# A change to a kernel

A Trainium2 kernel in raw Bass. Each change is traced through the code before it is run; then its result is given, and at the end why.

## The inputs

The reference program's inputs, by name, type and shape:

~~~text
x: float32 [4, 512, 1024]
ctx_4096: float32 [4, 64, 1024]
g_xattn: float32 [1]
g_ffn: float32 [1]
L0_xattn_Wq: float32 [1024, 1024]
L0_xattn_bq: float32 [1024]
L0_xattn_Wk: float32 [1024, 1024]
L0_xattn_bk: float32 [1024]
L0_ffn_weight: float32 [1024, 1024]
L0_ffn_bias: float32 [1024]
L0_ffn_gate_w: float32 [8, 1024]
L0_ffn_in_channel_scale: float32 [8, 1024]
L0_ffn_out_channel_scale: float32 [8, 1024]
~~~

## The kernel

This version passes the check below.

~~~python
import concourse.bass as bass
from concourse import mybir
from contextlib import ExitStack
class Steps:
    def __init__(self, eng, sem):
        self.eng, self.sem, self.count, self.loop = eng, sem, 0, 0
    def done(self, instruction):
        instruction.then_inc(self.sem, 1)
        self.count += 1
    def wait(self):
        self.eng.wait_ge(self.sem, self.loop + self.count)
def gated_cross_attention_and_routed_ffn(nc, x_rows, x_cols, ctx_rows, ctx_cols, g_xattn, g_ffn, wq_rows, bq_cols,
                                         wk_cols, bk_cols, w_cols, ffn_bias, gate_w, in_scale, out_scale, y_rows):
    f32, f32r = mybir.dt.float32, mybir.dt.float32r
    ALU, ACT, AX = mybir.AluOpType, mybir.ActivationFunctionType, mybir.AxisListType
    P = 128
    T, D = x_rows.shape
    NB, NC = ctx_rows.shape[0], ctx_rows.shape[1]
    E = gate_w.shape[0]
    CH = D // P
    NT = T // P
    TPB = NT // NB
    H = D // 2
    CW = D + E
    AW = CW // 3
    KW = P
    EPS = 1e-5
    SC = float(D) ** -0.5
    CTX = NB * NC
    LATER = (3, 4, 5, 6, 3, 5, 6, 5)
    GRP = 32
    ctx = ExitStack()
    with ctx:
        def sb(name, shape, dt=f32):
            return ctx.enter_context(nc.sbuf_tensor(name, shape, dt))
        def sem(name):
            return ctx.enter_context(nc.semaphore(name))
        wk_sb = sb("wk_sb", [P, CH * D])
        wq_sb = sb("wq_sb", [P, CH * D])
        ctxT = sb("ctxT", [P, CH, CTX])
        kT = sb("kT", [P, CH, CTX])
        kqg = sb("kqg", [P, NB * CH * KW])
        signT = sb("signT", [P, CH, D], f32r)
        w_stage = sb("w_stage", [P, 2, D])
        ctxs = sb("ctxs", [P, NB * CW], f32r)
        scales = sb("scales", [P, 2, D], f32r)
        x_sb = sb("x_sb", [P, 2, D])
        xT_sb = sb("xT_sb", [P, 2, CH, P])
        x1 = sb("x1", [P, 2, D])
        aT_hi = sb("aT_hi", [P, 2, CH, P], f32r)
        aT_lo = sb("aT_lo", [P, 2, CH, P], f32r)
        ident = sb("ident", [P, P])
        ones = sb("ones", [P, P])
        cbias = sb("cbias", [P, CTX])
        cacc = sb("cacc", [P, CTX])
        cgs = sb("cgs", [P, CTX // P, E])
        wq_mean = sb("wq_mean", [P, CH])
        nmean0 = sb("nmean0", [P, 1])
        ssq0 = sb("ssq0", [P, 1])
        eps_d = sb("eps_d", [P, 1])
        bqT = sb("bqT", [P, CH])
        bkT = sb("bkT", [P, CH])
        gates = sb("gates", [P, 2])
        tgates = sb("tgates", [P, 2])
        att_hi = sb("att_hi", [P, P], f32r)
        att_lo = sb("att_lo", [P, P], f32r)
        s_sb = sb("s_sb", [P, NC])
        e_sb = sb("e_sb", [P, NC])
        e2 = sb("e2", [P, 2, NC])
        route = sb("route", [P, 4, GRP])
        routeT = sb("routeT", [P, P], f32r)
        xgate = sb("xgate", [P, 2, E])
        logit = sb("logit", [P, E])
        eroute = sb("eroute", [P, E])
        hold = sb("hold", [P, 1])
        neg_half = sb("neg_half", [P, 1])
        st = sb("st", [P, 2, 6])
        mv0 = sb("mv0", [P, 2])
        mv1 = sb("mv1", [P, 2, 2])
        veps0 = sb("veps0", [P, 1])
        veps1 = sb("veps1", [P, 1])
        rstd0 = sb("rstd0", [P, 1])
        rstd1 = sb("rstd1", [P, 2])
        rfin = sb("rfin", [P, 2])
        nmax = sb("nmax", [P, 1])
        esum = sb("esum", [P, 1])
        erec = sb("erec", [P, 1])
        rmax = sb("rmax", [P, 1])
        rbias = sb("rbias", [P, 1])
        rsum = sb("rsum", [P, 1])
        rrec = sb("rrec", [P, 1])
        bank = [ctx.enter_context(nc.psum_tensor(f"bank{i}", [P, H], f32)) for i in range(8)]
        wk3 = wk_sb[:, :].rearrange("p (c d) -> p c d", c=CH)
        wq3 = wq_sb[:, :].rearrange("p (c d) -> p c d", c=CH)
        ctx_raw = wk_sb[:, 0:NB * CW].rearrange("p (b d) -> p b d", b=NB)
        scale_raw = wk_sb[:, NB * CW:NB * CW + 2 * D].rearrange("p (s d) -> p s d", s=2)
        bias_bc = wk_sb[:, NB * CW + 2 * D:NB * CW + 3 * D]
        junk = wk_sb[:, NB * CW + 3 * D:NB * CW + 3 * D + D // 2].bitcast(mybir.dt.bfloat16)
        x1b = wk_sb[:, 0:2 * D].rearrange("p (s d) -> p s d", s=2)
        a_sb = wk_sb[:, 2 * D:3 * D]
        os_sb = scale_raw
        y_sb = wq_sb[:, 0:2 * D].rearrange("p (s d) -> p s d", s=2)
        gw = x1[0:E, 1, :]
        w_raw = [buf[:, c, :] for buf in (w_stage, x1, w_stage, w_stage) for c in range(2)]
        kqg4 = kqg[:, :].rearrange("p (b c w) -> p b c w", b=NB, c=CH)
        gwT = kqg4[:, NB - 1, :, :]
        ctxs3 = ctxs[:, :].rearrange("p (b d) -> p b d", b=NB)
        gw_loaded = sem("gw_loaded")
        small_loaded = sem("small_loaded")
        ctxT_loaded = [sem(f"ctxT_loaded{c}") for c in range(CH)]
        wq_means = sem("wq_means")
        gwT_zero = sem("gwT_zero")
        kqb_made = sem("kqb_made")
        kqb_ready = sem("kqb_ready")
        ssq0_ready = sem("ssq0_ready")
        gates_copied = sem("gates_copied")
        wk_loaded = [sem(f"wk_loaded{c}") for c in range(CH)]
        wq_loaded = [sem(f"wq_loaded{c}") for c in range(CH)]
        ctx_loaded = [sem(f"ctx_loaded{i}") for i in range(2)]
        scale_loaded = sem("scale_loaded")
        bias_loaded = sem("bias_loaded")
        w_loaded = [sem(f"w_loaded{c}") for c in range(CH)]
        x_loaded = [sem(f"x_loaded{s}") for s in range(2)]
        xT_loaded = [sem(f"xT_loaded{s}") for s in range(2)]
        y_free = [sem(f"y_free{s}") for s in range(2)]
        consts = sem("consts")
        scale_zero = sem("scale_zero")
        gw_ready = sem("gw_ready")
        gwT_made = sem("gwT_made")
        gwT_ready = sem("gwT_ready")
        tanh_ready = sem("tanh_ready")
        k_made = sem("k_made")
        kT_act = sem("kT_act")
        kT_dve = sem("kT_dve")
        wq_centred = sem("wq_centred")
        kq_made = sem("kq_made")
        kq_act = sem("kq_act")
        kq_dve = sem("kq_dve")
        cacc_ready = sem("cacc_ready")
        cbias_made = sem("cbias_made")
        cbias_ready = sem("cbias_ready")
        cg_made = sem("cg_made")
        cg_ready = sem("cg_ready")
        ctx_hi = sem("ctx_hi")
        ctx_lo = sem("ctx_lo")
        scale_hi = sem("scale_hi")
        scale_lo = sem("scale_lo")
        sign_ready = sem("sign_ready")
        gb_ready = sem("gb_ready")
        act_steps = sem("act_steps")
        dve_steps = sem("dve_steps")
        pool_steps = sem("pool_steps")
        scores_made = sem("scores_made")
        rstd0_ready = sem("rstd0_ready")
        nmax_ready = sem("nmax_ready")
        exp_ready = sem("exp_ready")
        e2_ready = sem("e2_ready")
        attT_made = sem("attT_made")
        att_hi_ready = sem("att_hi_ready")
        att_lo_ready = sem("att_lo_ready")
        attended_made = sem("attended_made")
        x1_ready = sem("x1_ready")
        x1b_ready = sem("x1b_ready")
        veps1_ready = sem("veps1_ready")
        rstd1_ready = sem("rstd1_ready")
        rbias_ready = sem("rbias_ready")
        rexp_ready = sem("rexp_ready")
        route_ready = sem("route_ready")
        routeT_made = sem("routeT_made")
        route_hi = sem("route_hi")
        route_lo = sem("route_lo")
        is_made = sem("is_made")
        os_made = sem("os_made")
        os_ready = sem("os_ready")
        a_ready = sem("a_ready")
        aT_made = sem("aT_made")
        aT_hi_ready = sem("aT_hi_ready")
        aT_lo_ready = sem("aT_lo_ready")
        ffn_made = sem("ffn_made")
        scaled_ready = sem("scaled_ready")
        y_ready = sem("y_ready")
        last_y_ready = sem("last_y_ready")
        block = ctx.enter_context(nc.Block())
        def half(h):
            return slice(h * H, (h + 1) * H)
        def pairs(eng, steps, per_pair, iteration):
            with eng.Fori(0, (NT - 4) // 2) as i:
                if steps is not None:
                    start, steps.loop = steps.count, i * per_pair
                for c in range(2):
                    iteration(2 * i + (2 + c), c, (2 * i + (3 + c)) // TPB)
                if steps is not None:
                    assert steps.count - start == per_pair, steps.count - start
                    steps.loop, steps.count = 0, start + per_pair * ((NT - 4) // 2)
        @block.sync
        def _(sp):
            sp.dma_start(gw, gate_w).then_inc(gw_loaded, 16)
            for c in range(CH):
                sp.dma_start(ctxT[:, c, :], ctx_cols[:, c, :]).then_inc(ctxT_loaded[c], 16)
                sp.dma_start(wk3[:, c, :], wk_cols[c * P:(c + 1) * P, :]).then_inc(wk_loaded[c], 16)
            for c in range(CH):
                sp.dma_start(wq3[:, c, :], wq_rows[c * P:(c + 1) * P, :]).then_inc(wq_loaded[c], 16)
            def load(t, s):
                sp.dma_start(xT_sb[:, s, :, :], x_cols[bass.ds(t * P, P), :, :]).then_inc(xT_loaded[s], 16)
                sp.dma_start(x_sb[:, s, :], x_rows[bass.ds(t * P, P), :]).then_inc(x_loaded[s], 16)
            for t in range(2):
                load(t, t)
            def load_w(c):
                sp.dma_start(w_raw[c], w_cols[c * P:(c + 1) * P, :]).then_inc(w_loaded[c], 16)
            sp.wait_ge(gwT_made, 1)
            for c in range(4):
                load_w(c)
            for c in (4, 5):
                sp.wait_ge(sign_ready, c - 3)
                load_w(c)
            sp.wait_ge(k_made, CH)
            def load_context(b0):
                for d in range(2):
                    sp.dma_start(ctx_raw[d * NC:(d + 1) * NC, b0:b0 + 2, 0:D],
                                 ctx_rows[b0:b0 + 2].rearrange("b p d -> p b d")).then_inc(ctx_loaded[b0 // 2], 16)
            load_context(0)
            sp.wait_ge(scale_zero, 1)
            for g in range(4):
                for n, src in enumerate((in_scale, out_scale)):
                    sp.dma_start(scale_raw[g * GRP:g * GRP + E, n, :], src).then_inc(scale_loaded, 16)
            for c in (6, 7):
                sp.wait_ge(sign_ready, c - 1)
                load_w(c)
            load_context(2)
            sp.dma_start(bias_bc, ffn_bias.rearrange("(a n) -> a n", a=1).to_broadcast([P, D])).then_inc(bias_loaded, 16)
            def load_into_used(t, s):
                sp.wait_ge(scores_made, t - 1)
                sp.wait_ge(x1_ready, t - 1)
                load(t, s)
            def store(t, s):
                for h in range(2):
                    if isinstance(t, int) and 2 * t + h == 2 * NT - 1:
                        sp.wait_ge(last_y_ready, 1)
                    else:
                        sp.wait_ge(y_ready, 2 * t + (h + 1))
                    sp.dma_start(y_rows[bass.ds(t * P, P), half(h)], y_sb[:, s, half(h)]).then_inc(y_free[s], 16)
            load_into_used(2, 0)
            sp.wait_ge(kqb_made, CH)
            for s in range(2):
                sp.sem_inc(y_free[s], 16)
            load_into_used(3, 1)
            with sp.Fori(0, (NT - 4) // 2) as i:
                for c in range(2):
                    store(2 * i + c, c)
                    load_into_used(2 * i + (4 + c), c)
            for t in range(NT - 4, NT):
                store(t, t % 2)
            for s in range(2):
                sp.wait_ge(y_free[s], 32 * (NT // 2) + 16)
        @block.gpsimd
        def _(pool):
            steps = Steps(pool, pool_steps)
            steps.done(nc.gpsimd.memset(ident[:, :], 0.0))
            nc.gpsimd.memset(kqg4[:, :, :, NC + E:KW], 0.0)
            nc.gpsimd.memset(gwT[:, :, 0:NC], 0.0).then_inc(gwT_zero, 1)
            steps.wait()
            nc.gpsimd.affine_select(out=ident[:, :], in_=ident[:, :], compare_op=ALU.not_equal, fill=1.0, base=0,
                                    pattern=[[-1, P]], channel_multiplier=1).then_inc(consts, 1)
            nc.gpsimd.memset(ones[:, :], 1.0).then_inc(consts, 1)
            nc.gpsimd.memset(eps_d[:, :], EPS * D)
            nc.gpsimd.memset(neg_half[:, :], -0.5)
            nc.gpsimd.memset(route[:, :, :], 0.0).then_inc(consts, 1)
            pool.wait_ge(k_made, CH)
            nc.gpsimd.memset(scale_raw, 0.0).then_inc(scale_zero, 1)
            def x_rstd(t):
                pool.wait_ge(ssq0_ready, t + 1)
                steps.done(nc.gpsimd.tensor_tensor(veps0[:, :], ssq0[:, :], eps_d[:, :], ALU.add))
                steps.wait()
                nc.gpsimd.tensor_tensor(rstd0[:, :], veps0[:, :], neg_half[:, :], ALU.pow).then_inc(rstd0_ready, 1)
            def iteration(j, s, b=None, prev=True, cur=True, nxt=True):
                def add_up(h):
                    if h == 0:
                        pool.wait_ge(x1b_ready, j)
                    pool.wait_ge(scaled_ready, 2 * j + (h - 1))
                    nc.gpsimd.tensor_tensor(y_sb[:, 1 - s, half(h)], y_sb[:, 1 - s, half(h)],
                                            x1b[:, 1 - s, half(h)], ALU.add).then_inc(y_ready, 1)
                if prev:
                    add_up(0)
                    if cur:
                        add_up(1)
                if nxt and not (isinstance(j, int) and j + 2 >= NT):
                    x_rstd(j + 2)
                if nxt:
                    pool.wait_ge(veps1_ready, j + 2)
                    nc.gpsimd.tensor_tensor(rstd1[:, 1 - s:2 - s], veps1[:, :], neg_half[:, :], ALU.pow)\
                      .then_inc(rstd1_ready, 1)
                    if prev:
                        pool.wait_ge(y_ready, 2 * j)
                    nc.gpsimd.tensor_tensor(x1b[:, 1 - s, :], x1[:, 1 - s, :], bias_bc, ALU.add).then_inc(x1b_ready, 1)
            pool.wait_ge(consts, 3)
            x_rstd(0)
            pool.wait_ge(rstd0_ready, 1)
            pool.wait_ge(scale_hi, 1)
            for g in (1, 3):
                if g == 3:
                    pool.wait_ge(scale_lo, 1)
                rows = slice(g * GRP, (g + 1) * GRP)
                nc.gpsimd.tensor_tensor(scales[rows, :, :], scale_raw[rows, :, :], scales[rows, :, :].bitcast(f32),
                                        ALU.subtract).then_inc(scale_lo, 1)
            pool.wait_ge(scale_lo, 2)
            pool.wait_ge(gb_ready, 1)
            iteration(-1, 1, prev=False, cur=False)
            iteration(0, 0, prev=False)
            iteration(1, 1)
            pairs(pool, steps, 2, iteration)
            iteration(NT - 2, 0)
            iteration(NT - 1, 1, nxt=False)
            iteration(NT, 0, cur=False, nxt=False)
        @block.scalar
        def _(act):
            act.dma_start(bqT[:, :], bq_cols).then_inc(small_loaded, 16)
            act.dma_start(bkT[:, :], bk_cols).then_inc(small_loaded, 16)
            act.dma_start(gates[:, 0:1], g_xattn.rearrange("(a n) -> a n", a=1).to_broadcast([P, 1])).then_inc(small_loaded, 16)
            act.dma_start(gates[:, 1:2], g_ffn.rearrange("(a n) -> a n", a=1).to_broadcast([P, 1])).then_inc(small_loaded, 16)
            steps = Steps(act, act_steps)
            for c in range(CH):
                act.wait_ge(wq_loaded[c], 16)
                nc.scalar.activation(signT[:, c, :], wq3[:, c, :], ACT.Copy, scale=1.0 / D,
                                     accum_out=wq_mean[:, c:c + 1]).then_inc(wq_means, 1)
            act.wait_ge(small_loaded, 64)
            nc.scalar.activation(tgates[:, :], gates[:, :], ACT.Tanh).then_inc(tanh_ready, 1)
            def x_statistics(t, s, out):
                act.wait_ge(x_loaded[s], 16 * (t // 2) + 16)
                steps.done(nc.scalar.activation(out, x_sb[:, s, :], ACT.Copy, scale=-1.0 / D,
                                                accum_out=nmean0[:, 0:1]))
                steps.wait()
                nc.scalar.activation(out, x_sb[:, s, :], ACT.Square, bias=nmean0[:, 0:1],
                                     accum_out=ssq0[:, 0:1]).then_inc(ssq0_ready, 1)
            for c in range(0, CH, 2):
                act.wait_ge(k_made, c + 1)
                nc.scalar.activation(kT[:, c, :], bank[c][:, 0:CTX], ACT.Identity, bias=bkT[:, c:c + 1]).then_inc(kT_act, 1)
            for m in range(CTX // P):
                act.wait_ge(cg_made, m + 1)
                nc.scalar.activation(cgs[:, m, :], bank[m][:, NC:NC + E], ACT.Copy).then_inc(cg_ready, 1)
            act.wait_ge(wq_means, CH)
            x_statistics(0, 0, signT[:, 0, :])
            def context_high(b):
                act.wait_ge(ctx_loaded[b // 2], 32)
                nc.scalar.activation(ctxs3[:, b, :], ctx_raw[:, b, :], ACT.Copy).then_inc(ctx_hi, 1)
            def signs(chunks):
                for n in chunks:
                    act.wait_ge(w_loaded[n], 16)
                    nc.scalar.activation(signT[:, n, :], w_raw[n], ACT.Sign).then_inc(sign_ready, 1)
            def kq_out(m, first, made, ready):
                act.wait_ge(made, m + 1)
                src = bank[m if first == 0 else LATER[m]][:, 0:2 * NC].rearrange("p (b n) -> p b n", b=2)
                nc.scalar.activation(kqg4[:, first:first + 2, m, 0:NC], src, ACT.Copy).then_inc(ready, 1)
            act.wait_ge(ssq0_ready, 1)
            signs(range(0, 2))
            kq_out(0, 0, kq_made, kq_act)
            signs(range(2, 4))
            kq_out(2, 0, kq_made, kq_act)
            signs(range(4, 6))
            kq_out(4, 0, kq_made, kq_act)
            act.wait_ge(cbias_made, 1)
            nc.scalar.activation(cbias[:, :], bank[7][:, 0:CTX], ACT.Copy, scale=SC).then_inc(cbias_ready, 1)
            act.wait_ge(scale_loaded, 16 * 8)
            nc.scalar.activation(scales[:, :, :], scale_raw, ACT.Copy).then_inc(scale_hi, 1)
            kq_out(6, 0, kq_made, kq_act)
            act.wait_ge(gates_copied, 1)
            context_high(0)
            context_high(1)
            kq_out(0, 2, kqb_made, kqb_ready)
            context_high(2)
            def iteration(j, s, b=None, prev=True, cur=True, nxt=True, kqb=0):
                if cur:
                    act.wait_ge(routeT_made, j + 1)
                    nc.scalar.activation(routeT[:, :], bank[2][:, 0:P], ACT.Copy).then_inc(route_hi, 1)
                if nxt:
                    act.wait_ge(nmax_ready, j + 2)
                    nc.scalar.activation(e_sb[:, :], s_sb[:, :], ACT.Exp, bias=nmax[:, 0:1],
                                         accum_out=esum[:, 0:1]).then_inc(exp_ready, 1)
                if kqb == 2:
                    kq_out(5, 2, kqb_made, kqb_ready)
                if cur:
                    for h in range(2):
                        act.wait_ge(os_made, 2 * j + (h + 1))
                        nc.scalar.activation(os_sb[:, s, half(h)], bank[h][:, :], ACT.Copy).then_inc(os_ready, 1)
                if kqb == 1:
                    context_high(3)
                    kq_out(1, 2, kqb_made, kqb_ready)
                if nxt:
                    act.wait_ge(attT_made, j + 2)
                    nc.scalar.activation(att_hi[:, :], bank[7][:, 0:P], ACT.Copy).then_inc(att_hi_ready, 1)
                if kqb == 1:
                    x_statistics(1, 1, junk)
                    kq_out(2, 2, kqb_made, kqb_ready)
                    signs(range(6, CH))
                if kqb == 2:
                    kq_out(6, 2, kqb_made, kqb_ready)
                if cur:
                    for h in range(2):
                        act.wait_ge(aT_made, 2 * j + (h + 1))
                        nc.scalar.activation(aT_hi[:, s, h * CH // 2:(h + 1) * CH // 2, :],
                                             bank[3 + h][:, :].rearrange("p (c t) -> p c t", t=P), ACT.Copy)\
                          .then_inc(aT_hi_ready, 1)
                if kqb == 1:
                    for m in range(3, 5):
                        kq_out(m, 2, kqb_made, kqb_ready)
                if kqb == 2:
                    kq_out(7, 2, kqb_made, kqb_ready)
                if nxt and not (isinstance(j, int) and not 0 <= j < NT - 2):
                    x_statistics(j + 2, s, junk)
                if nxt:
                    act.wait_ge(rbias_ready, j + 2)
                    nc.scalar.activation(eroute[:, :], logit[:, :], ACT.Exp, bias=rbias[:, 0:1],
                                         scale=rstd1[:, 1 - s:2 - s], accum_out=rsum[:, 0:1]).then_inc(rexp_ready, 1)
            iteration(-1, 1, prev=False, cur=False, kqb=1)
            iteration(0, 0, prev=False, kqb=2)
            iteration(1, 1)
            pairs(act, steps, 2, iteration)
            iteration(NT - 2, 0)
            iteration(NT - 1, 1, nxt=False)
        @block.vector
        def _(dve):
            steps = Steps(dve, dve_steps)
            def mean_var(src, out):
                for h in range(2):
                    last = nc.vector.bn_stats(st[0:src.shape[0], h, :], src[:, half(h)])
                steps.done(last)
                steps.wait()
                nc.vector.memset(hold[:, :], 0.0)
                steps.done(nc.vector.bn_aggr(out, st[0:src.shape[0], :, :]))
                steps.wait()
            dve.wait_ge(gw_loaded, 16)
            mean_var(gw, mv0[0:E, :])
            nc.vector.tensor_scalar(gw, gw, mv0[0:E, 0:1], None, ALU.subtract).then_inc(gw_ready, 1)
            dve.wait_ge(gwT_zero, 1)
            dve.wait_ge(gwT_made, 1)
            turned = bank[7][:, 0:CH * E].rearrange("p (c e) -> p c e", e=E)
            for b in range(NB):
                last = nc.vector.tensor_copy(kqg4[:, b, :, NC:NC + E], turned)
            last.then_inc(gwT_ready, 1)
            for c in range(CH):
                dve.wait_ge(wq_means, c + 1)
                nc.vector.tensor_scalar(wq3[:, c, :], wq3[:, c, :], wq_mean[:, c:c + 1], None, ALU.subtract).then_inc(wq_centred, 1)
            dve.wait_ge(small_loaded, 64)
            for c in range(1, CH, 2):
                dve.wait_ge(k_made, c + 1)
                nc.vector.tensor_scalar(kT[:, c, :], bank[c][:, 0:CTX], bkT[:, c:c + 1], None, ALU.add).then_inc(kT_dve, 1)
            dve.wait_ge(kT_dve, CH // 2)
            dve.wait_ge(kT_act, CH // 2)
            for c in range(CH):
                if c == 0:
                    ins = nc.vector.tensor_scalar(cacc[:, :], kT[:, c, :], bqT[:, c:c + 1], None, ALU.mult)
                else:
                    ins = nc.vector.scalar_tensor_tensor(out=cacc[:, :], in0=kT[:, c, :], scalar=bqT[:, c:c + 1],
                                                         in1=cacc[:, :], op0=ALU.mult, op1=ALU.add)
                if c == CH - 1:
                    ins.then_inc(cacc_ready, 1)
                else:
                    steps.done(ins)
                    steps.wait()
            dve.wait_ge(cg_ready, CTX // P)
            for b in range(NB):
                rows = slice((b % 2) * NC, (b % 2 + 1) * NC)
                for d in range(2):
                    last = nc.vector.tensor_copy(ctx_raw[d * NC:(d + 1) * NC, b, D:CW], cgs[rows, b // 2, :])
            last.then_inc(gates_copied, 1)
            def context_low(b):
                dve.wait_ge(ctx_hi, b + 1)
                nc.vector.tensor_tensor(ctxs3[NC:P, b, :], ctx_raw[NC:P, b, :], ctxs3[NC:P, b, :].bitcast(f32),
                                        ALU.subtract).then_inc(ctx_lo, 1)
            def kq_out(m):
                dve.wait_ge(kq_made, m + 1)
                nc.vector.tensor_copy(kqg4[:, 0:2, m, 0:NC], bank[m][:, 0:2 * NC].rearrange("p (b n) -> p b n", b=2))\
                  .then_inc(kq_dve, 1)
            for m in range(1, CH, 2):
                kq_out(m)
            for b in range(2):
                context_low(b)
            def iteration(j, s, b=None, prev=True, cur=True, nxt=True, first=False):
                n = 1 - s
                def scale_output(h):
                    dve.wait_ge(ffn_made, 2 * j + (h - 1))
                    nc.vector.scalar_tensor_tensor(out=y_sb[:, n, half(h)], in0=bank[5 + h][:, :],
                                                   scalar=rfin[:, n:n + 1], in1=os_sb[:, n, half(h)],
                                                   op0=ALU.mult, op1=ALU.mult).then_inc(scaled_ready, 1)
                def low_half(h):
                    dve.wait_ge(aT_hi_ready, 2 * j + (h + 1))
                    chunks = slice(h * CH // 2, (h + 1) * CH // 2)
                    nc.vector.tensor_tensor(aT_lo[:, s, chunks, :], bank[3 + h][:, :].rearrange("p (c t) -> p c t", t=P),
                                            aT_hi[:, s, chunks, :].bitcast(f32), ALU.subtract).then_inc(aT_lo_ready, 1)
                if nxt:
                    dve.wait_ge(scores_made, j + 2)
                    dve.wait_ge(rstd0_ready, j + 2)
                    steps.done(nc.vector.scalar_tensor_tensor(
                        out=s_sb[:, :], in0=bank[7][:, 0:NC], scalar=rstd0[:, 0:1],
                        in1=cbias[:, bass.ds(b * NC, NC)], op0=ALU.mult, op1=ALU.add))
                    nc.vector.tensor_copy(xgate[:, n, :], bank[7][:, NC:NC + E])
                    steps.wait()
                    nc.vector.reduce_max(nmax[:, :], s_sb[:, :], AX.X, negate=True).then_inc(nmax_ready, 1)
                if cur:
                    dve.wait_ge(route_hi, j + 1)
                    nc.vector.tensor_tensor(routeT[NC:P, :], bank[2][NC:P, 0:P], routeT[NC:P, :].bitcast(f32),
                                            ALU.subtract).then_inc(route_lo, 1)
                if prev:
                    dve.wait_ge(y_free[n], 32 * ((j - 1) // 2) + 16)
                    scale_output(0)
                if nxt:
                    dve.wait_ge(exp_ready, j + 2)
                    steps.done(nc.vector.reciprocal(erec[:, :], esum[:, :]))
                    steps.wait()
                    nc.vector.tensor_scalar(e2[:, :, :], e_sb[:, :].unsqueeze(1).to_broadcast([P, 2, NC]),
                                            erec[:, 0:1], tgates[:, 0:1], ALU.mult, ALU.mult).then_inc(e2_ready, 1)
                if first:
                    context_low(2)
                if cur:
                    for h in range(2):
                        dve.wait_ge(is_made, 2 * j + (h + 1))
                        nc.vector.scalar_tensor_tensor(out=a_sb[:, half(h)], in0=x1[:, s, half(h)],
                                                       scalar=mv1[:, s, 0:1], in1=bank[3 + h][:, :],
                                                       op0=ALU.subtract, op1=ALU.mult).then_inc(a_ready, 1)
                if nxt:
                    dve.wait_ge(att_hi_ready, j + 2)
                    nc.vector.tensor_tensor(att_lo[:, :], bank[7][:, 0:P], att_hi[:, :].bitcast(f32),
                                            ALU.subtract).then_inc(att_lo_ready, 1)
                if prev:
                    scale_output(1)
                if prev and not cur:
                    dve.wait_ge(x1b_ready, j)
                    dve.wait_ge(scaled_ready, 2 * j)
                    nc.vector.tensor_tensor(y_sb[:, n, half(1)], y_sb[:, n, half(1)], x1b[:, n, half(1)],
                                            ALU.add).then_inc(last_y_ready, 1)
                if first:
                    context_low(3)
                    dve.wait_ge(bias_loaded, 16)
                    nc.vector.tensor_scalar(bias_bc, bias_bc, tgates[:, 1:2], None, ALU.mult).then_inc(gb_ready, 1)
                if cur:
                    low_half(0)
                    low_half(1)
                if nxt:
                    dve.wait_ge(attended_made, j + 2)
                    if not (isinstance(j, int) and j < 1):
                        dve.wait_ge(x1b_ready, j)
                    for i in range(3):
                        cols = slice(i * AW, min((i + 1) * AW, D))
                        last = nc.vector.tensor_tensor(x1[:, n, cols], x_sb[:, n, cols],
                                                       bank[i][:, 0:cols.stop - cols.start], ALU.add)
                    last.then_inc(x1_ready, 1)
                    steps.done(nc.vector.tensor_tensor(logit[:, :], xgate[:, n, :], bank[2][:, D - 2 * AW:AW], ALU.add))
                    dve.wait_ge(x1_ready, j + 2)
                    mean_var(x1[:, n, :], mv1[:, n, :])
                    nc.vector.tensor_scalar(veps1[:, :], mv1[:, n, 1:2], EPS, None, ALU.add).then_inc(veps1_ready, 1)
                    steps.wait()
                    steps.done(nc.vector.reduce_max(rmax[:, :], logit[:, :], AX.X, negate=True))
                    steps.wait()
                    dve.wait_ge(rstd1_ready, j + 2)
                    nc.vector.tensor_scalar(rbias[:, :], rmax[:, :], rstd1[:, n:n + 1], None, ALU.mult)\
                      .then_inc(rbias_ready, 1)
                    nc.vector.tensor_scalar(rfin[:, n:n + 1], rstd1[:, n:n + 1], tgates[:, 1:2], None, ALU.mult)
                    dve.wait_ge(rexp_ready, j + 2)
                    steps.done(nc.vector.reciprocal(rrec[:, :], rsum[:, :]))
                    steps.wait()
                    nc.vector.tensor_scalar(route[:, :, 0:E], eroute[:, :].unsqueeze(1).to_broadcast([P, 4, E]),
                                            rrec[:, 0:1], None, ALU.mult).then_inc(route_ready, 1)
            dve.wait_ge(cbias_ready, 1)
            dve.wait_ge(tanh_ready, 1)
            iteration(-1, 1, 0, prev=False, cur=False, first=True)
            iteration(0, 0, 0, prev=False)
            iteration(1, 1, 0)
            pairs(dve, steps, 2 * 7, iteration)
            iteration(NT - 2, 0, NB - 1)
            iteration(NT - 1, 1, nxt=False)
            iteration(NT, 0, cur=False, nxt=False)
        @block.tensor
        def _(pe):
            pe.wait_ge(consts, 1)
            pe.wait_ge(gw_ready, 1)
            for c in range(CH):
                last = nc.tensor.transpose(bank[7][:, c * E:(c + 1) * E], gw[:, c * P:(c + 1) * P], ident[0:E, 0:E])
            last.then_inc(gwT_made, 1)
            for c in range(CH):
                pe.wait_ge(ctxT_loaded[c], 16)
                pe.wait_ge(wk_loaded[c], 16)
                for m in range(CH):
                    if c == 0 and m == 7:
                        pe.wait_ge(gwT_ready, 1)
                    last = nc.tensor.matmul(bank[m][:, 0:CTX], wk3[:, c, m * P:(m + 1) * P], ctxT[:, c, :],
                                            start=(c == 0), stop=(c == CH - 1))
                    if c == CH - 1:
                        last.then_inc(k_made, 1)
            for m in range(CTX // P):
                pe.wait_ge((kT_act, kT_dve)[m], 1)
                for c in range(CH):
                    last = nc.tensor.matmul(bank[m][:, 0:KW], ctxT[:, c, m * P:(m + 1) * P], gwT[:, c, :],
                                            start=(c == 0), stop=(c == CH - 1))
                last.then_inc(cg_made, 1)
            def kq(out, m, first, made):
                for c in range(CH):
                    last = nc.tensor.matmul(out[:, 0:2 * NC], wq3[:, c, m * P:(m + 1) * P],
                                            kT[:, c, first * NC:(first + 2) * NC], start=(c == 0), stop=(c == CH - 1))
                last.then_inc(made, 1)
            pe.wait_ge(kT_act, CH // 2)
            pe.wait_ge(kT_dve, CH // 2)
            pe.wait_ge(wq_centred, CH)
            pe.wait_ge(consts, 3)
            for m in range(CH):
                if m < CTX // P:
                    pe.wait_ge(cg_ready, m + 1)
                if m == 4:
                    pe.wait_ge(cacc_ready, 1)
                    nc.tensor.matmul(bank[7][:, 0:CTX], ones[:, :], cacc[:, :], start=True, stop=True)\
                      .then_inc(cbias_made, 1)
                if m == 7:
                    pe.wait_ge(cbias_ready, 1)
                kq(bank[m], m, 0, kq_made)
            def kq_later(m):
                if LATER[m] in LATER[:m]:
                    pe.wait_ge(kqb_ready, max(k for k in range(m) if LATER[k] == LATER[m]) + 1)
                kq(bank[LATER[m]], m, 2, kqb_made)
            def ffn(t, s, quarters):
                for q in quarters:
                    h, part = q // 4, q % 4 // 2
                    if q % 4 == 0 and not (isinstance(t, int) and t < 1):
                        pe.wait_ge(scaled_ready, 2 * t + (h - 1))
                    if q < 2:
                        pe.wait_ge(aT_hi_ready, 2 * t + (q + 1))
                    if q == 2:
                        pe.wait_ge(aT_lo_ready, 2 * t + 2)
                    src = (aT_hi, aT_lo)[part]
                    for c in range(q % 2 * 4, q % 2 * 4 + 4):
                        last = nc.tensor.matmul(bank[5 + h][:, :], src[:, s, c, :], signT[:, c, half(h)],
                                                start=(part == 0 and c == 0), stop=(part == 1 and c == CH - 1))
                    if q % 4 == 3:
                        last.then_inc(ffn_made, 1)
            def iteration(j, s, b=None, prev=True, cur=True, nxt=True, kqb=0):
                n = 1 - s
                if prev:
                    ffn(j - 1, n, range(4))
                if nxt:
                    pe.wait_ge(xT_loaded[n], 16 * ((j + 1) // 2) + 16)
                    for c in range(CH):
                        last = nc.tensor.matmul(bank[7][:, 0:KW], xT_sb[:, n, c, :],
                                                kqg[:, bass.ds(b * (CH * KW) + c * KW, KW)],
                                                start=(c == 0), stop=(c == CH - 1))
                    last.then_inc(scores_made, 1)
                if prev:
                    ffn(j - 1, n, range(4, 5 if nxt else 6))
                if cur:
                    pe.wait_ge(route_ready, j + 1)
                    nc.tensor.transpose(bank[2][:, 0:P], route[:, :, :].rearrange("p g e -> p (g e)"), ident[:, :])\
                      .then_inc(routeT_made, 1)
                if prev:
                    ffn(j - 1, n, range(5, 6) if nxt else range(6, 7))
                if kqb == 2:
                    kq_later(5)
                    pe.wait_ge(scale_lo, 2)
                    pe.wait_ge(kqb_ready, 5)
                if cur:
                    pe.wait_ge(route_hi, j + 1)
                    pe.wait_ge(route_lo, j + 1)
                    for k, first, made in ((0, 3, is_made), (1, 0, os_made)):
                        for h in range(2):
                            nc.tensor.matmul(bank[first + h][:, :], routeT[:, :], scales[:, k, half(h)],
                                             start=True, stop=True).then_inc(made, 1)
                if kqb == 1:
                    kq_later(1)
                if prev and nxt:
                    ffn(j - 1, n, range(6, 7))
                if nxt:
                    pe.wait_ge(e2_ready, j + 2)
                    nc.tensor.transpose(bank[7][:, 0:P], e2[:, :, :].rearrange("p a n -> p (a n)"), ident[:, :])\
                      .then_inc(attT_made, 1)
                if kqb == 1:
                    kq_later(2)
                if kqb == 2:
                    kq_later(6)
                if prev:
                    ffn(j - 1, n, range(7, 8))
                if cur:
                    for h in range(2):
                        pe.wait_ge(a_ready, 2 * j + (h + 1))
                        for c in range(CH // 2):
                            k = h * CH // 2 + c
                            last = nc.tensor.transpose(bank[3 + h][:, c * P:(c + 1) * P], a_sb[:, k * P:(k + 1) * P],
                                                       ident[:, :])
                        last.then_inc(aT_made, 1)
                if kqb == 2:
                    kq_later(7)
                if nxt:
                    if kqb == 1:
                        pe.wait_ge(ctx_lo, 1)
                    pe.wait_ge(att_hi_ready, j + 2)
                    pe.wait_ge(att_lo_ready, j + 2)
                    if not (isinstance(j, int) and j < 0):
                        pe.wait_ge(os_ready, 2 * j + 2)
                    for i in range(3):
                        for part, src in enumerate((att_hi, att_lo)):
                            last = nc.tensor.matmul(bank[i][:, 0:AW], src[:, :], ctxs[:, bass.ds(b * CW + i * AW, AW)],
                                                    start=(part == 0), stop=(part == 1))
                    last.then_inc(attended_made, 1)
                if kqb == 1:
                    for m in range(3, 5):
                        kq_later(m)
            pe.wait_ge(kq_dve, 2)
            kq_later(0)
            pe.wait_ge(kq_act, CH // 2)
            pe.wait_ge(kq_dve, CH // 2)
            iteration(-1, 1, 0, prev=False, cur=False, kqb=1)
            iteration(0, 0, 0, prev=False, kqb=2)
            pe.wait_ge(kqb_ready, CH)
            pe.wait_ge(sign_ready, CH)
            iteration(1, 1, 0)
            pe.wait_ge(ctx_lo, NB)
            pairs(pe, None, 0, iteration)
            iteration(NT - 2, 0, NB - 1)
            iteration(NT - 1, 1, nxt=False)
            iteration(NT, 0, cur=False, nxt=False)
def kernel(**inputs):
    import numpy as np
    import concourse.bacc as bacc
    from concourse.bass_utils import run_bass_kernel_spmd
    P = 128
    a = {k: np.asarray(v) for k, v in inputs.items()}
    x = a["x"].reshape(-1, a["x"].shape[-1])
    T, D = x.shape
    CH = D // P
    ctx = a["ctx_4096"]
    def columns(v):
        return v.reshape(CH, P, -1).transpose(1, 0, 2)
    arrays = {
        "x_rows": x,
        "x_cols": x.reshape(T // P, P, CH, P).transpose(0, 3, 2, 1).reshape(T, CH, P),
        "ctx_rows": ctx,
        "ctx_cols": columns(ctx.reshape(-1, D).T),
        "g_xattn": a["g_xattn"],
        "g_ffn": a["g_ffn"],
        "wq_rows": a["L0_xattn_Wq"],
        "bq_cols": columns(a["L0_xattn_bq"][:, None])[:, :, 0],
        "wk_cols": a["L0_xattn_Wk"].T,
        "bk_cols": columns(a["L0_xattn_bk"][:, None])[:, :, 0],
        "w_cols": a["L0_ffn_weight"].T,
        "ffn_bias": a["L0_ffn_bias"],
        "gate_w": a["L0_ffn_gate_w"],
        "in_scale": a["L0_ffn_in_channel_scale"],
        "out_scale": a["L0_ffn_out_channel_scale"],
    }
    nc = bacc.Bacc("TRN2", target_bir_lowering=False, num_devices=1)
    feeds, args = {}, []
    for name, v in arrays.items():
        v = np.ascontiguousarray(v)
        feeds[f"in_{name}"] = v
        args.append(nc.dram_tensor(f"in_{name}", v.shape, mybir.dt.from_np(v.dtype), kind="ExternalInput").ap())
    args.append(nc.dram_tensor("out_y", (T, D), mybir.dt.float32, kind="ExternalOutput").ap())
    gated_cross_attention_and_routed_ffn(nc, *args)
    r = run_bass_kernel_spmd(nc, [feeds], core_ids=[0])
    return r.results[0]["out_y"].reshape(a["x"].shape)
~~~

## The check

Each version is built for the chip and then run in the instruction-level simulator with its race detector on. The run must end, and the outputs must be finite and agree with the reference within bounds. A version can fail by a data race, a semaphore race, a deadlock, NaN or inf, wrong values, a read of memory that it has not written, or a refusal by the build. The simulator fills memory that was never written with NaN and refuses most reads of bytes that still belong to an earlier tile.

## Change 1, to the kernel above

~~~diff
--- before.py
+++ after.py
@@ -27,6 +27,7 @@
     EPS = 1e-5
     SC = float(D) ** -0.5
     CTX = NB * NC
+    WARM = 8
     LATER = (3, 4, 5, 6, 3, 5, 6, 5)
     GRP = 32
     ctx = ExitStack()
@@ -114,6 +115,8 @@
         kqb_ready = sem("kqb_ready")
         ssq0_ready = sem("ssq0_ready")
         gates_copied = sem("gates_copied")
+        wk0_loaded = sem("wk0_loaded")
+        ones_ready = sem("ones_ready")
         wk_loaded = [sem(f"wk_loaded{c}") for c in range(CH)]
         wq_loaded = [sem(f"wq_loaded{c}") for c in range(CH)]
         ctx_loaded = [sem(f"ctx_loaded{i}") for i in range(2)]
@@ -194,10 +197,15 @@
                     steps.loop, steps.count = 0, start + per_pair * ((NT - 4) // 2)
         @block.sync
         def _(sp):
-            sp.dma_start(gw, gate_w).then_inc(gw_loaded, 16)
             for c in range(CH):
                 sp.dma_start(ctxT[:, c, :], ctx_cols[:, c, :]).then_inc(ctxT_loaded[c], 16)
-                sp.dma_start(wk3[:, c, :], wk_cols[c * P:(c + 1) * P, :]).then_inc(wk_loaded[c], 16)
+                if c == 0:
+                    sp.dma_start(wk3[:, c, half(0)], wk_cols[0:P, half(0)]).then_inc(wk0_loaded, 16)
+                    sp.dma_start(wk3[:, c, half(1)], wk_cols[0:P, half(1)]).then_inc(wk_loaded[c], 16)
+                else:
+                    sp.dma_start(wk3[:, c, :], wk_cols[c * P:(c + 1) * P, :]).then_inc(wk_loaded[c], 16)
+                if c == 1:
+                    sp.dma_start(gw, gate_w).then_inc(gw_loaded, 16)
             for c in range(CH):
                 sp.dma_start(wq3[:, c, :], wq_rows[c * P:(c + 1) * P, :]).then_inc(wq_loaded[c], 16)
             def load(t, s):
@@ -207,8 +215,9 @@
                 load(t, t)
             def load_w(c):
                 sp.dma_start(w_raw[c], w_cols[c * P:(c + 1) * P, :]).then_inc(w_loaded[c], 16)
-            sp.wait_ge(gwT_made, 1)
             for c in range(4):
+                if c == 3:
+                    sp.wait_ge(gwT_made, 1)
                 load_w(c)
             for c in (4, 5):
                 sp.wait_ge(sign_ready, c - 3)
@@ -261,7 +270,6 @@
             steps.wait()
             nc.gpsimd.affine_select(out=ident[:, :], in_=ident[:, :], compare_op=ALU.not_equal, fill=1.0, base=0,
                                     pattern=[[-1, P]], channel_multiplier=1).then_inc(consts, 1)
-            nc.gpsimd.memset(ones[:, :], 1.0).then_inc(consts, 1)
             nc.gpsimd.memset(eps_d[:, :], EPS * D)
             nc.gpsimd.memset(neg_half[:, :], -0.5)
             nc.gpsimd.memset(route[:, :, :], 0.0).then_inc(consts, 1)
@@ -292,7 +300,7 @@
                     if prev:
                         pool.wait_ge(y_ready, 2 * j)
                     nc.gpsimd.tensor_tensor(x1b[:, 1 - s, :], x1[:, 1 - s, :], bias_bc, ALU.add).then_inc(x1b_ready, 1)
-            pool.wait_ge(consts, 3)
+            pool.wait_ge(consts, 2)
             x_rstd(0)
             pool.wait_ge(rstd0_ready, 1)
             pool.wait_ge(scale_hi, 1)
@@ -334,9 +342,6 @@
             for c in range(0, CH, 2):
                 act.wait_ge(k_made, c + 1)
                 nc.scalar.activation(kT[:, c, :], bank[c][:, 0:CTX], ACT.Identity, bias=bkT[:, c:c + 1]).then_inc(kT_act, 1)
-            for m in range(CTX // P):
-                act.wait_ge(cg_made, m + 1)
-                nc.scalar.activation(cgs[:, m, :], bank[m][:, NC:NC + E], ACT.Copy).then_inc(cg_ready, 1)
             act.wait_ge(wq_means, CH)
             x_statistics(0, 0, signT[:, 0, :])
             def context_high(b):
@@ -353,6 +358,9 @@
             act.wait_ge(ssq0_ready, 1)
             signs(range(0, 2))
             kq_out(0, 0, kq_made, kq_act)
+            for m in range(CTX // P):
+                act.wait_ge(cg_made, m + 1)
+                nc.scalar.activation(cgs[:, m, :], bank[5 + m][:, NC:NC + E], ACT.Copy).then_inc(cg_ready, 1)
             signs(range(2, 4))
             kq_out(2, 0, kq_made, kq_act)
             signs(range(4, 6))
@@ -427,15 +435,10 @@
                 nc.vector.memset(hold[:, :], 0.0)
                 steps.done(nc.vector.bn_aggr(out, st[0:src.shape[0], :, :]))
                 steps.wait()
+            nc.vector.memset(ones[:, :], 1.0).then_inc(ones_ready, 1)
             dve.wait_ge(gw_loaded, 16)
             mean_var(gw, mv0[0:E, :])
             nc.vector.tensor_scalar(gw, gw, mv0[0:E, 0:1], None, ALU.subtract).then_inc(gw_ready, 1)
-            dve.wait_ge(gwT_zero, 1)
-            dve.wait_ge(gwT_made, 1)
-            turned = bank[7][:, 0:CH * E].rearrange("p (c e) -> p c e", e=E)
-            for b in range(NB):
-                last = nc.vector.tensor_copy(kqg4[:, b, :, NC:NC + E], turned)
-            last.then_inc(gwT_ready, 1)
             for c in range(CH):
                 dve.wait_ge(wq_means, c + 1)
                 nc.vector.tensor_scalar(wq3[:, c, :], wq3[:, c, :], wq_mean[:, c:c + 1], None, ALU.subtract).then_inc(wq_centred, 1)
@@ -443,6 +446,12 @@
             for c in range(1, CH, 2):
                 dve.wait_ge(k_made, c + 1)
                 nc.vector.tensor_scalar(kT[:, c, :], bank[c][:, 0:CTX], bkT[:, c:c + 1], None, ALU.add).then_inc(kT_dve, 1)
+            dve.wait_ge(gwT_zero, 1)
+            dve.wait_ge(gwT_made, 1)
+            turned = bank[7][:, CTX:CTX + CH * E].rearrange("p (c e) -> p c e", e=E)
+            for b in range(NB):
+                last = nc.vector.tensor_copy(kqg4[:, b, :, NC:NC + E], turned)
+            last.then_inc(gwT_ready, 1)
             dve.wait_ge(kT_dve, CH // 2)
             dve.wait_ge(kT_act, CH // 2)
             for c in range(CH):
@@ -570,39 +579,43 @@
             iteration(NT, 0, cur=False, nxt=False)
         @block.tensor
         def _(pe):
-            pe.wait_ge(consts, 1)
-            pe.wait_ge(gw_ready, 1)
-            for c in range(CH):
-                last = nc.tensor.transpose(bank[7][:, c * E:(c + 1) * E], gw[:, c * P:(c + 1) * P], ident[0:E, 0:E])
-            last.then_inc(gwT_made, 1)
+            pe.wait_ge(ones_ready, 1)
+            for _ in range(WARM):
+                nc.tensor.matmul(bank[7][:, 0:P], ones[:, :], ones[:, :], start=True, stop=True)
             for c in range(CH):
                 pe.wait_ge(ctxT_loaded[c], 16)
-                pe.wait_ge(wk_loaded[c], 16)
+                pe.wait_ge(wk0_loaded if c == 0 else wk_loaded[c], 16)
                 for m in range(CH):
-                    if c == 0 and m == 7:
-                        pe.wait_ge(gwT_ready, 1)
+                    if c == 0 and m == CH // 2:
+                        pe.wait_ge(wk_loaded[0], 16)
                     last = nc.tensor.matmul(bank[m][:, 0:CTX], wk3[:, c, m * P:(m + 1) * P], ctxT[:, c, :],
                                             start=(c == 0), stop=(c == CH - 1))
                     if c == CH - 1:
                         last.then_inc(k_made, 1)
-            for m in range(CTX // P):
-                pe.wait_ge((kT_act, kT_dve)[m], 1)
-                for c in range(CH):
-                    last = nc.tensor.matmul(bank[m][:, 0:KW], ctxT[:, c, m * P:(m + 1) * P], gwT[:, c, :],
-                                            start=(c == 0), stop=(c == CH - 1))
-                last.then_inc(cg_made, 1)
+            pe.wait_ge(consts, 1)
+            pe.wait_ge(gw_ready, 1)
+            for c in range(CH):
+                last = nc.tensor.transpose(bank[7][:, CTX + c * E:CTX + (c + 1) * E], gw[:, c * P:(c + 1) * P],
+                                           ident[0:E, 0:E])
+            last.then_inc(gwT_made, 1)
             def kq(out, m, first, made):
                 for c in range(CH):
                     last = nc.tensor.matmul(out[:, 0:2 * NC], wq3[:, c, m * P:(m + 1) * P],
                                             kT[:, c, first * NC:(first + 2) * NC], start=(c == 0), stop=(c == CH - 1))
                 last.then_inc(made, 1)
+            pe.wait_ge(wq_centred, CH)
             pe.wait_ge(kT_act, CH // 2)
             pe.wait_ge(kT_dve, CH // 2)
-            pe.wait_ge(wq_centred, CH)
-            pe.wait_ge(consts, 3)
             for m in range(CH):
-                if m < CTX // P:
-                    pe.wait_ge(cg_ready, m + 1)
+                if m == 2:
+                    pe.wait_ge(gwT_ready, 1)
+                    for i in range(CTX // P):
+                        for c in range(CH):
+                            last = nc.tensor.matmul(bank[5 + i][:, 0:KW], ctxT[:, c, i * P:(i + 1) * P], gwT[:, c, :],
+                                                    start=(c == 0), stop=(c == CH - 1))
+                        last.then_inc(cg_made, 1)
+                if m in (5, 6):
+                    pe.wait_ge(cg_ready, m - 4)
                 if m == 4:
                     pe.wait_ge(cacc_ready, 1)
                     nc.tensor.matmul(bank[7][:, 0:CTX], ones[:, :], cacc[:, :], start=True, stop=True)\
~~~

### Trace

1. The hunks, in order.
- `WARM = 8`: a constant.
- Two semaphores, `wk0_loaded` and `ones_ready`.
- SP: chunk 0 of `wk3` is loaded as two halves; `gw` is loaded after chunk 1.
- SP: the `gwT_made` wait moves to just before `load_w(3)`.
- Pool: the `ones` memset goes, and `consts` now ends at 2.
- ACT: the `cgs` copies move after `kq_out(0, 0, ...)` and read `bank[5 + m]`.
- DVE: memsets `ones`; the `turned` copy moves after the `kT` writes and reads `bank[7]` from column CTX.
- PE: eight warm-up matmuls into `bank[7]`; the gate transposes move after the K matmuls, to `bank[7][:, CTX:...]`; the `cg` matmuls move to m == 2 and banks 5 and 6; the `consts` 3 wait goes.

2. Shapes. `e2` viewed as (a n) is transposed into the 128 partitions of `bank[7][:, 0:P]`, so 2*NC = 128 and NC = 64. `bank` has H columns, one 2 KiB bank, so H = 512, D = 1024, CH = 8. With `load_context(2)` as the last pair, NB = 4 and CTX = 256. E fits a 32-row group. The transposes use columns 256 to 256 + 8E, at most 512, inside the bank.

3. Split load. PE waits `wk0_loaded` 16 for c = 0 and reads columns 0 to 511 for m = 0..3; at m = 4 it waits `wk_loaded[0]` 16 for 512 to 1023. Each semaphore has one DMA, so 16 means landed. `half` is defined above the block. This closes.

4. `gw` overlaps `x1[:, 1, :]`, and `w_raw[3]` is that slot. Can `load_w(0..2)` touch it? They write `w_stage` 0, `w_stage` 1 and `x1` 0. `load_w(3)` follows `gwT_made`, which follows PE's reads, which follow `gw_ready`. Later loads wait on `sign_ready` as before. This closes.

5. `ones`. DVE writes it and increments `ones_ready`; PE waits 1 before the first warm-up matmul, and the later `cacc` matmul is behind that same wait. Both operands are fp32 in SBUF and the output is 128 columns of PSUM. The first K matmul into bank 7 has start=True and follows in PE order, so the warm-up result is overwritten and never read.

6. `consts`. The increments are `affine_select` (1) and the `route` memset (2), both Pool. PE waits 1 before using `ident`. Without the `consts` 3 wait, who orders the `route` memset before DVE writes `route`? Pool waits `consts` 2, then runs `x_rstd(0)`, which increments `rstd0_ready`; DVE waits `rstd0_ready` 1 in iteration -1 before writing `route`. PE's read waits `route_ready`. This chain holds.

7. Gate columns. DVE waits `gwT_zero` and `gwT_made`, copies `turned` into columns NC:NC+E for all four b, and increments `gwT_ready`. PE waits it at m == 2, before `cg`. The kqb writes over `gwT` columns 0:NC come only after `kqb_made`, issued behind `cg` on PE. Closed.

8. Banks 5 and 6. PE has waited `kT_act` 4 and `kT_dve` 4 before any `kq`, so the K sums there have been read. `cg` i = 0 writes bank 5 and i = 1 bank 6; ACT reads them after `cg_made` 1 and 2. `kq(5)` waits `cg_ready` 1 and `kq(6)` waits 2, from `m - 4`. Closed.

9. Is there a wait cycle? ACT reaches `cg_made` after `kq_made` 1, which PE posts at m = 0. PE at m = 2 needs `gwT_ready` from DVE, which needs its own `kT_dve` instructions, and `k_made` and `gwT_made`, both earlier on PE. PE at m = 4 needs `cacc_ready`, which DVE posts before it waits `cg_ready`. ACT's `signs(2, 4)` needs `load_w(3)`, hence `gwT_made`, already posted. No cycle appears.

10. Bank 7 at the end of K. The last matmul, c = 7 and m = 7, makes `k_made` 8. DVE then executes, for c = 7, `nc.vector.tensor_scalar(kT[:, c, :], bank[c][:, 0:CTX], ...)`, reading bank 7, columns 0 to 255. PE's next instructions are `pe.wait_ge(consts, 1)`, `pe.wait_ge(gw_ready, 1)` and eight transposes writing bank 7 from column 256. Does anything hold the transposes behind that read?
`gw_ready` is incremented before the wq centring loop, thus before DVE's read. `consts` 1 comes from Pool. PE's wait on `kT_dve` stands after the transposes. In the other direction, DVE's wait on `gwT_made` stands after its c = 7 read. Neither order is imposed.

11. Are the disjoint columns enough? The Trainium skill's PSUM page says that a TensorE write and a VectorE read of one bank and quadrant at once raise `PSUM_COLLISION`, disjoint columns included, and that guarding must be by bank and quadrant. The gate transposes write E output partitions starting at 0, in quadrant 0; the DVE read covers all 128 partitions, quadrant 0 included. So they share bank and quadrant.

12. Can they overlap in time? Both are released at the same moment if DVE is already waiting for `k_made` 8. DVE may still be centring `wq3`, in which case the transposes finish first; the wq loads are queued behind wk, so either case is plausible. The old code had no such pair: PE waited `gwT_ready` before m = 7 wrote bank 7, and the transposes preceded K.

13. Of the other uses of bank 7, the `turned` read precedes `gwT_ready`, which PE waits at m == 2, before the `cbias` matmul at m == 4; `kq(7)` waits `cbias_ready`. These are ordered.

14. Values, initialisation and deadlock all close. The one open point is the unordered bank 7 pair: DVE's c = 7 read against the gate transposes. No bytes overlap, so a purely byte-wise detector, or a schedule with DVE late, would let it through; judged by bank it is a conflict. The forecast is a PSUM bank conflict, with real doubt.

Verdict before the run: it fails with a data race (chance of passing: 45 in 100).

### Result

The version failed with a data race.

~~~text
PsumBankConflict: PSUM bank conflict (core 0): DVE READ(bank7) and the earlier PE WRITE(bank7) both use PSUM bank 7, partitions 0-31, and nothing orders them: the earlier instruction is PE instruction #80 and engine DVE is only synchronized with PE instructions through #72.
Prior Instruction I-1180 :  PE Matmult out=[dt.float32@bank7_set+312:[[512, 128], [1, 8]]] in=[dt.float32@ident_set:[[128, 8], [1, 8]], dt.float32@x1_set+1920:[[2048, 8], [1, 128]]] start_tensor_calc=True stop_tensor_calc=True is_transpose=True tile_size=(32, 128) tile_position=(0, 0)  update:S[gwT_made]++1
Current Instruction I-630 : DVE TensorScalarPtr wait:S[k_made]>=8 out=[dt.float32@kT_set+1792:[[2048, 128], [1, 256]]] in=[dt.float32@bank7_set:[[512, 128], [1, 256]], dt.float32@bkT_set+7:[[8, 128], [1, 1]]] op0=AluOpType.add reverse0=False op1=AluOpType.bypass reverse1=False apply_transpose=False is_tensor_scalar_addr=False is_scalar_tensor_tensor=False is_tensor_tensor_scan=False negate_second_output=False  update:S[kT_dve]++1
~~~

## Trying a fix

Step 10 found this fault. PE #80 is the last gate transpose, at column 312 of bank7; DVE's `kT` read waits only `k_made` 8, posted by the last K matmul, #72. The transposes need `kT_dve` at CH // 2 before them, keeping their later place.

~~~diff
--- before.py
+++ after.py
@@ -595,4 +595,5 @@
             pe.wait_ge(consts, 1)
             pe.wait_ge(gw_ready, 1)
+            pe.wait_ge(kT_dve, CH // 2)
             for c in range(CH):
                 last = nc.tensor.transpose(bank[7][:, CTX + c * E:CTX + (c + 1) * E], gw[:, c * P:(c + 1) * P],
~~~

The fourth `kT_dve` increment comes from the c = 7 read itself, so all eight transposes now follow it. No cycle arises: DVE reaches that read from `gw_ready`, `wq_means`, `small_loaded` and `k_made`, none of which needs `gwT_made`. Banks 5 and 6 are guarded by the later waits and `cg_ready`, and the `cbias` matmul follows `gwT_ready`. The remaining risk is a second fault elsewhere in the reordered setup, hidden by this one. Chance of passing: 90 in 100.

The patched version passed the check.

The run confirms that ordering the gate transposes behind DVE's c = 7 read satisfies the check; it was not run on a chip. The patch cures the fault and gives up overlap of the transposes with DVE's `kT` reads. Bank 3 behind `kT_dve` 2 is another place, untested. The forecast's "DVE reaches that read from `gw_ready`" is false: DVE posts `gw_ready` and waits for `gw_loaded`.

## Why change 1 failed

The deciding rule goes by bank and quadrant, not by column; it is the rule of the Trainium skill's PSUM page and of the check.

Before the change PE's `gwT_ready` wait before m = 7 kept the K sums out of bank 7 until the turned gates had been read.

A chip is exposed too: by that page an overlap in time raises `PSUM_COLLISION` and can spoil the read. Overlap on a chip was not run.

The trace in hindsight. Steps 10 and 11 decided it, and the cause is the right one.

Step 11 is false in "write E output partitions starting at 0, in quadrant 0". Each transpose turns [E, 128] into 128 partitions by E columns; the message prints `[[512, 128], [1, 8]]`, so E = 8 and all four quadrants are written. The shared quadrant 0 still holds.

The doubt in step 14, about a purely byte-wise detector, is settled: the check judges by bank. Step 14 is also false in "or a schedule with DVE late, would let it through": the message names the PE write as the earlier instruction and the DVE read as the current one, so DVE was late in this run, and the check still failed it. Step 12's guess about timing was not needed, since the message objects to the missing order.

Step 9's finding of no cycle carries over to the patched version: the added `kT_dve` wait depends on nothing that follows the transposes, and the version passed.

To carry over. When a PSUM write is moved into free columns of a bank, check that a wait, or a chain of waits, orders it against every other engine's access to that bank and quadrant, including the read that drains the bank's earlier result.
